# A change to a kernel

A Trainium2 kernel in raw Bass. Each change is traced through the code before it is run; then its result is given, and at the end why.

## The inputs

From the reference program:

~~~python
kernel_name = 'mk_decoder_postln_d4_seqx_r4_43de13'
~~~

The reference program's inputs, by name, type and shape:

~~~text
x: float32 [2, 1024, 256]
ctx_1024: float32 [2, 154, 256]
mask_1xSxS2_ff0: float32 [1, 1024, 154]
L0_attn_Wq: float32 [256, 256]
L0_attn_Wk: float32 [256, 256]
L0_attn_Wv: float32 [256, 256]
L0_attn_Wb: float32 [256, 4]
L0_attn_conv_q: float32 [256, 1, 4]
L0_attn_conv_k: float32 [256, 1, 4]
L0_attn_conv_v: float32 [256, 1, 4]
L0_attn_g: float32 [64]
L0_attn_Wo: float32 [256, 256]
L0_xattn_Wq: float32 [256, 256]
L0_xattn_bq: float32 [256]
L0_xattn_Wk: float32 [256, 16]
L0_xattn_bk: float32 [16]
L0_xattn_Wv: float32 [256, 16]
L0_xattn_bv: float32 [16]
L0_xattn_Wo: float32 [256, 256]
L0_xattn_bo: float32 [256]
L0_ffn_index_b: int32 [512]
L0_ffn_index_t: int32 [512]
L0_ffn_sw1: float32 [128, 256]
L0_ffn_sb1: float32 [128]
L0_ffn_sw2: float32 [128, 256]
L0_ffn_sb2: float32 [128]
L0_ffn_sw3: float32 [256, 128]
L0_ffn_sb3: float32 [256]
L0_ffn_s_ln_g: float32 [128]
L0_ffn_s_ln_b: float32 [128]
L0_ffn_sg_w: float32 [1, 256]
L0_ffn_sg_b: float32 [1]
L0_ffn_eg_w: float32 [8, 256]
L0_ffn_eg_b: float32 [8]
L0_ffn_exp_bias: float32 [8]
L0_ffn_ew1: float32 [8, 128, 256]
L0_ffn_eb1: float32 [8, 128]
L0_ffn_ew2: float32 [8, 128, 256]
L0_ffn_eb2: float32 [8, 128]
L0_ffn_ew3: float32 [8, 256, 128]
L0_ffn_eb3: float32 [8, 256]
L0_ffn_sel_ln_g: float32 [128]
L0_ffn_sel_ln_b: float32 [128]
L1_attn_W_dq: float32 [256, 64]
L1_attn_W_uq: float32 [64, 256]
L1_attn_q_ln_g: float32 [64]
L1_attn_q_ln_b: float32 [64]
L1_attn_W_dkv: float32 [256, 64]
L1_attn_W_ukv: float32 [64, 512]
L1_attn_kv_ln_g: float32 [64]
L1_attn_kv_ln_b: float32 [64]
L1_attn_W_o: float32 [256, 256]
L1_xattn_kernel_q: float32 [1, 1, 256, 256]
L1_xattn_kernel_k: float32 [1, 1, 256, 256]
L1_xattn_kernel_v: float32 [1, 1, 256, 256]
L1_xattn_bias_q: float32 [256]
L1_xattn_bias_k: float32 [256]
L1_xattn_bias_v: float32 [256]
L1_ffn_w_gate: float32 [1024, 256]
L1_ffn_w_up: float32 [1024, 256]
L1_ffn_w_down: float32 [256, 1024]
L2_attn_W_qkv: float32 [768, 256]
L2_attn_W_out: float32 [256, 256]
L2_xattn_Wq: float32 [256, 256]
L2_xattn_bq: float32 [256]
L2_xattn_Wk: float32 [256, 256]
L2_xattn_bk: float32 [256]
L2_xattn_Wv: float32 [256, 256]
L2_xattn_bv: float32 [256]
L2_xattn_Wo: float32 [256, 256]
L2_xattn_bo: float32 [256]
L2_ffn_wqkv: float32 [2, 256, 1536]
L2_ffn_q_scale: float32 [2, 64]
L2_ffn_k_scale: float32 [2, 64]
L2_ffn_wo: float32 [2, 512, 256]
L2_ffn_ln_g: float32 [2, 256]
L2_ffn_ln_b: float32 [2, 256]
L2_ffn_w1: float32 [2, 256, 1364]
L2_ffn_b1: float32 [2, 1364]
L2_ffn_w2: float32 [2, 682, 256]
L2_ffn_b2: float32 [2, 256]
L3_attn_W_in: float32 [256, 1024]
L3_attn_conv_w: float32 [512, 1, 4]
L3_attn_conv_b: float32 [512]
L3_attn_W_out: float32 [512, 256]
L3_xattn_Wq: float32 [256, 256]
L3_xattn_bq: float32 [256]
L3_xattn_Wkv: float32 [256, 512]
L3_xattn_bkv: float32 [512]
L3_xattn_Wo: float32 [256, 256]
L3_xattn_bo: float32 [256]
L3_ffn_Wg: float32 [8, 256]
L3_ffn_W1: float32 [8, 256, 1024]
L3_ffn_b1: float32 [8, 1024]
L3_ffn_W2: float32 [8, 1024, 256]
L3_ffn_b2: float32 [8, 256]
~~~

## The kernel

This version passes the check below. Parts that the changes do not touch are left out, as marked.

~~~python
from contextlib import ExitStack, contextmanager
import numpy as np
import concourse.bass as bass
from concourse import mybir
F32 = mybir.dt.float32
BF16 = mybir.dt.bfloat16
I32 = mybir.dt.int32
U32 = mybir.dt.uint32
ALU = mybir.AluOpType
ACT = mybir.ActivationFunctionType
AX = mybir.AxisListType.X
P = 128
B = 2
S = 1024
D = 256
DC = D // P
TOK = B * S
NT = TOK // P
BLK = 512
NB = TOK // BLK
TPB = BLK // P
# ... lines 22 to 34 left out
    sems = {n: nc.alloc_semaphore(f"{n}_{nc.next_id()}") for n in names}
# ... lines 36 to 38 left out
def sbuf(es, nc, name, shape, dt=F32):
    return es.enter_context(nc.sbuf_tensor(f"{name}_{nc.next_id()}", shape, dt))
# ... lines 41 to 55 left out
        def _(sp):
            sp.dma_start(K.XT[0][:], w["xT"]).then_inc(s["loaded"], 16)
            sp.dma_start(K.ctxT[:], w["ctxT"]).then_inc(K.late, 16)
            sp.dma_start(K.Xtok[:], w["xtok"]).then_inc(K.late, 16)
            sp.wait_ge(s["loaded"], 16 * (1 + len(K.ahead)))
        @block.scalar
        def _(act):
            for dst, src in K.ahead:
                act.dma_start(dst, src).then_inc(s["loaded"], 16)
# ... lines 65 to 89 left out
def finish(nc, K, wt, src, n_k, bias=None, relu=False):
# ... lines 91 to 100 left out
        def _(sp):
            for dst, src in K.ahead:
                sp.dma_start(dst, src).then_inc(K.late, 16)
# ... lines 104 to 155 left out
        def _(pool):
            for t in range(NT) if bias is not None else ():
                pool.tensor_tensor(K.Xtok[:, t, :], K.Xtok[:, t, :], bias, ALU.add).then_inc(s["biased"], 1)
# ... lines 159 to 179 left out
    K.cur = 1 - K.cur
# ... lines 181 to 186 left out
        summed = lambda t: K.bank[2 + t % 4][:, 0:D]
        @block.sync
        def _(sp):
            for dst, src in K.ahead:
                sp.dma_start(dst, src).then_inc(K.late, 16)
# ... lines 192 to 269 left out
    K.cur = 1 - K.cur
def project(nc, K, es, n_m, n_k, wt, src, evac_act, evac_dve, n_blk=NB, loads=(), late=(), width=lambda j: BLK):
# ... lines 272 to 275 left out
        def _(sp):
            for dst, srcd in loads:
                sp.dma_start(dst, srcd).then_inc(s["loaded"], 16)
            for dst, srcd in late:
                sp.dma_start(dst, srcd).then_inc(K.late, 16)
# ... lines 281 to 315 left out
        def _(act):
            for dst, src in pairs[1::2]:
                act.dma_start(dst, src).then_inc(s["loaded"], 16)
# ... lines 319 to 321 left out
        def _(sp):
            sp.wait_ge(K.late, K.late_count)
def copy_to(dst, bias=None, relu=False):
# ... lines 325 to 327 left out
        return act.activation(dst(m, j), src, ACT.Relu if relu else ACT.Identity, bias=bias(m))
# ... lines 329 to 367 left out
        Wq, Wk, Wv, _, bq, bk, bv, _ = early_single(K)
# ... lines 369 to 383 left out
def ctx_values(nc, K, V, Wv, bias_row, relu, live=True):
# ... lines 385 to 414 left out
        Wq, Wk, Wv, _, bq, bk, bv, _ = early_single(K)
# ... lines 416 to 431 left out
            def _(sp):
                issue_ffn_weights(sp, K, w)
# ... lines 434 to 442 left out
            def _(act):
                for n in range(2 * NB):
                    act.wait_ge(s["done"], n + 1)
                    j, kt = divmod(n, 2)
                    act.activation(ST[:, kt, j * BLK:(j + 1) * BLK], K.bank[n][:], ACT.Relu, scale=float(D) ** -0.5).then_inc(s["relued"], 1)
# ... lines 448 to 456 left out
HD = D // HEADS
# ... lines 458 to 463 left out
GROUPS = ((0, 1, 2), (4, 5, 6), (3, 7))
# ... lines 465 to 467 left out
def inner(ap, n):
    return ap.unsqueeze(2).broadcast_to((ap.shape[0], ap.shape[1], n))
def cross_attention(nc, K, w, pre, scale, alibi=None, late=()):
    with ExitStack() as es:
        Wq, Wk, Wv, Wo, bq, bk, bv, bo = early_cross(K)
        OT = sbuf(es, nc, "OT", [P, DC, TOK])
        with ExitStack() as inside:
# ... lines 475 to 532 left out
            with phase(nc, K.sems, names) as (block, s):
# ... lines 534 to 600 left out
                def _(dve):
                    def minima(n, g):
                        heads = GROUPS[g]
# ... lines 604 to 698 left out
def L2_xattn(nc, K, w):
    with ExitStack() as es:
# ... lines 701 to 711 left out
        scale = float(D) ** -0.5
# ... lines 713 to 717 left out
            def _(pool):
                pool.memset(PT[:, :, 1, :], 0.0).then_inc(s["zeroed"], 1)
# ... lines 720 to 799 left out
        def _(sp):
            for dst, src in K.ahead:
                sp.dma_start(dst, src).then_inc(K.late, 16)
# ... lines 803 to 832 left out
    K.cur = 1 - K.cur
TAPS = 4
L3A_M = 4
def L3_attn_layout(i):
    cw = np.asarray(i["L3_attn_conv_w"]).reshape(4, P, TAPS).transpose(1, 0, 2)
    return {"L3a_Win": rows(i["L3_attn_W_in"]), "L3a_cw": np.ascontiguousarray(cw), "L3a_cb": cols(i["L3_attn_conv_b"]),
            "L3a_Wout": rows(i["L3_attn_W_out"])}
def L3_attn(nc, K, w):
    with ExitStack() as es:
        Wout = sbuf(es, nc, "Wout", [P, L3A_M, D])
        Y = sbuf(es, nc, "Y", [P, L3A_M, TOK])
        with ExitStack() as inside:
            Win, cw, cb = early_L3_attn(K)
            H = sbuf(inside, nc, "H", [P, L3A_M, B, TAPS - 1 + S])
            sg, ss = (sbuf(inside, nc, n, [P, 2, BLK]) for n in ("sigmoid", "sigmoid_of_conv"))
            acc = sbuf(inside, nc, "conv", [P, 2, BLK])
# ... lines 849 to 851 left out
            with phase(nc, K.sems, "padded done gated h_done conv_done silu_gated silu_done") as (block, s):
                @block.sync
                def _(sp):
                    sp.dma_start(Wout[:], w["L3a_Wout"]).then_inc(K.late, 16)
                N = len(steps)
                @block.tensor
                def _(pe):
                    for n, (m, j) in enumerate(steps):
                        if n >= 4:
                            pe.wait_ge(s["h_done"], n - 3)
                        for part in range(2):
                            for k in range(DC):
                                col = (part * L3A_M + m) * P
# ... lines 865 to 881 left out
                def _(pool):
                    pool.memset(H[:, :, :, 0:TAPS - 1], 0.0).then_inc(s["padded"], 1)
                    for n, (m, j) in enumerate(steps):
                        pool.wait_ge(s["silu_gated"], n + 1)
                        pool.tensor_tensor(Y[:, m, j * BLK:(j + 1) * BLK], acc[:, n % 2, :], ss[:, n % 2, :], ALU.mult).then_inc(s["silu_done"], 1)
# ... lines 887 to 926 left out
        def _(pool):
            pool.iota(ints[:], pattern=[[1, n]], base=0, channel_multiplier=0).then_inc(s["counted"], 1)
        @block.vector
        def _(dve):
            dve.wait_ge(s["counted"], 1)
            dve.tensor_copy(dst, ints[:])
def L3_ffn(nc, K, w):
    xT = K.XT[K.cur]
# ... lines 935 to 937 left out
    with ExitStack() as es:
# ... lines 939 to 948 left out
        GT = 4
        names = "gathered0 gathered1 gathered2 gathered3 stats_done std_done normed"
        with ExitStack() as inside, phase(nc, K.sems, names) as (block, s):
# ... lines 952 to 954 left out
            groups = [range(k, k + GT) for k in range(0, NT, GT)]
# ... lines 956 to 987 left out
            def _(act):
                for k in range(len(groups)):
                    act.wait_ge(s["stats_done"], k + 1)
                    v = st[:, k * GT:(k + 1) * GT]
                    act.activation(v[:, :, 8:9], v[:, :, 1:2], ACT.Sqrt, bias=K.eps[:, 0:1]).then_inc(s["std_done"], 1)
# ... lines 993 to 1010 left out
        at = sbuf(es, nc, "top_index", [P, NT, 8], U32)
        atf = sbuf(es, nc, "top_index_f", [P, NT, 8])
        one = sbuf(es, nc, "one_hot", [P, 2, NT, EXPERTS])
# ... lines 1014 to 1035 left out
            def _(pool):
                pool.iota(ints[:], pattern=[[1, P]], base=0, channel_multiplier=0).then_inc(s["counted"], 1)
                pool.iota(token_ints[:, 0], pattern=[[1, NT]], base=0, channel_multiplier=0).then_inc(s["counted"], 1)
                pool.iota(token_ints[:, 1], pattern=[[0, NT]], base=0, channel_multiplier=1).then_inc(s["counted"], 1)
# ... lines 1040 to 1290 left out
    K.held = ExitStack()
    K.held_W = [sbuf(K.held, nc, f"W{n}", [P, INNER * D // P]) for n in "gud"]
# ... lines 1293 to 1295 left out
def L1_ffn(nc, K, w):
    xT = K.XT[K.cur]
# ... lines 1298 to 1303 left out
            def _(sp):
                issue_ffn_weights(sp, K, w)
    W = K.held_W
    with ExitStack() as es:
# ... lines 1308 to 1390 left out
                def _(pool):
                    pool.memset(minus_round[:], -ROUND).then_inc(s["constant"], 1)
                    pool.memset(plus_round[:], ROUND).then_inc(s["constant"], 1)
# ... lines 1394 to 1396 left out
        both = lambda b: K.psum[:, b:b + 2, :].rearrange("p c n -> p (c n)")
        names = "gate_done up_done silu_done h_done unit_done scale_done stepped hq_done turned turned_out down_done down_out"
        with phase(nc, K.sems, names) as (block, s):
            big = sbuf(es, nc, "h_big", [P, 2])
            unit, inv, out_scale = (sbuf(es, nc, n, [P, 4]) for n in ("h_unit", "h_inverse", "out_scale"))
            G = sbuf(es, nc, "gate", [P, 2, INNER])
# ... lines 1403 to 1515 left out
    K.held = None
# ... lines 1517 to 1519 left out
def L2_attn(nc, K, w):
    xT = K.XT[K.cur]
# ... lines 1522 to 1541 left out
                def _(sp):
                    sp.dma_start(Wo[:], w["L2a_Wo"]).then_inc(K.late, 16)
# ... lines 1544 to 1683 left out
def feature_ln(nc, K, J, n, halves_, src, dst, g, b):
    with ExitStack() as es, phase(nc, K.sems, "mean_done centred squared var_done std_done normed out") as (block, s):
        sq = sbuf(es, nc, "squares", [P, 2, halves_, BLK])
# ... lines 1687 to 1746 left out
def feature_ln_rows(nc, K, J, n, halves_, src, dst, g, b, late=()):
    K.late_count += 16 * len(late)
    with ExitStack() as es, phase(nc, K.sems, "prepared mean_done centred squared var_done std_done recip_done spread normed out") as (block, s):
        sq = sbuf(es, nc, "squares", [P, 2, halves_, BLK])
# ... lines 1751 to 1753 left out
        def _(sp):
            for dst, src_ in late:
                sp.dma_start(dst, src_).then_inc(K.late, 16)
        @block.gpsimd
        def _(pool):
            pool.memset(std[:], 0.0).then_inc(s["prepared"], 1)
            pool.memset(wide[:], 0.0).then_inc(s["prepared"], 1)
            pool.wait_ge(s["prepared"], 2)
            pool.tensor_copy(wide[:, n - 1:n], J[:, 0:1]).then_inc(s["prepared"], 1)
# ... lines 1763 to 1821 left out
    turned = np.roll(np.arange(D).reshape(DC, P), P // 2, axis=1).ravel()
# ... lines 1823 to 1828 left out
def L1_attn_values(nc, K, cT, ukv, V):
    with phase(nc, K.sems, "zeroed done act_out dve_out") as (block, s):
        heads = lambda ap, par: ap.rearrange("p c (g two d) -> p c g two d", two=2, d=HD)[:, :, :, par, :]
        product = lambda t: K.bank[t % 8][:, 0:D].rearrange("p (c k) -> p c k", c=DC)
        @block.gpsimd
        def _(pool):
            for par in range(2):
                pool.memset(V[:, par].rearrange("p c t k -> p (c t k)"), 0.0).then_inc(s["zeroed"], 1)
        @block.tensor
        def _(pe):
            for t in range(NT):
                if t >= 8:
                    pe.wait_ge(s["act_out"] if t % 2 == 0 else s["dve_out"], (t - 8) // 2 + 1)
                pe.matmul(K.bank[t % 8][:, 0:D], cT[:, t * P:(t + 1) * P], ukv[:, D:2 * D], start=True, stop=True).then_inc(s["done"], 1)
# ... lines 1843 to 1856 left out
def L1_attn(nc, K, w):
    xT = K.XT[K.cur]
    QT_ = S // P
    OT = K.XT[1 - K.cur]
    with ExitStack() as es:
        Wo = sbuf(es, nc, "Wo", [P, DC, D])
        with ExitStack() as inside:
# ... lines 1864 to 1866 left out
            masked = sbuf(inside, nc, "masked", [P, P], BF16)
            sign = sbuf(inside, nc, "sign", [P, HPC])
            scale = float(HD) ** -0.5
# ... lines 1870 to 1884 left out
                    def _(dve):
                        dve.tensor_scalar(masked[:], K.above[:], -1.0, None, ALU.mult)
                        dve.tensor_scalar(sign[:], K.head_rows[:], -scale, None, ALU.mult)
# ... lines 1888 to 1912 left out
            with phase(nc, K.sems, names) as (block, s):
# ... lines 1914 to 1917 left out
                def _(pool):
                    def spread_queries(u):
# ... lines 1920 to 1922 left out
                        t0 = b * S + q * P
# ... lines 1924 to 1997 left out
                def _(dve):
                    def recip(u):
# ... lines 2000 to 2003 left out
                    def output(u):
                        c, b, q = units[u]
                        dve.wait_ge(s["rt_out"], u + 1)
                        t0 = b * S + q * P
# ... lines 2008 to 2081 left out
        def _(act):
            for t in range(0, NT, 2):
                act.wait_ge(s["turned"], t + 1)
                act.activation(xo[:, :, t * P:(t + 1) * P], K.bank[t % 8][:, 0:D].rearrange("p (c k) -> p c k", c=2), ACT.Copy).then_inc(s["act_out"], 1)
        @block.vector
        def _(dve):
            for t in range(1, NT, 2):
                dve.wait_ge(s["turned"], t + 1)
                dve.tensor_copy(xo[:, :, t * P:(t + 1) * P], K.bank[t % 8][:, 0:D].rearrange("p (c k) -> p c k", c=2)).then_inc(s["dve_out"], 1)
def L0_ffn(nc, K, w):
    xT = K.XT[K.cur]
# ... lines 2093 to 2095 left out
    with ExitStack() as es:
# ... lines 2097 to 2103 left out
        G = sbuf(es, nc, "gates", [P, PT4, L0E + 1])
        home = sbuf(es, nc, "home_row", [P, NT], U32)
        number_experts(nc, K, es, num[:], L0E)
        with ExitStack() as inn:
# ... lines 2108 to 2119 left out
            with ExitStack() as ix, phase(nc, K.sems, "loaded rows_out counted index_done picked turned out") as (block, s):
# ... lines 2121 to 2180 left out
                def _(act):
                    for q in range(PT4):
                        act.wait_ge(s["turned"], q + 1)
                        act.activation(XmT[:, :, q * P:(q + 1) * P], K.bank[q][:, 0:D].rearrange("p (c k) -> p c k", c=2), ACT.Copy).then_inc(s["out"], 1)
            arrive(nc, K)
            with ExitStack() as up, phase(nc, K.sems, "done silu_done z_done") as (block, s):
# ... lines 2187 to 2200 left out
                def _(act):
                    for n in range(NJ):
# ... lines 2203 to 2205 left out
                        act.activation(sl[:, n % 2, :], K.bank[2 * (n % 4)][:], ACT.Silu, bias=b1[:, expert(n):expert(n) + 1]).then_inc(s["silu_done"], 1)
                @block.vector
                def _(dve):
                    for n in range(NJ):
                        dve.wait_ge(s["silu_done"], n + 1)
                        dve.scalar_tensor_tensor(out=Z[:, n, :], in0=K.bank[2 * (n % 4) + 1][:], scalar=b2[:, expert(n):expert(n) + 1], in1=sl[:, n % 2, :],
                                                 op0=ALU.add, op1=ALU.mult).then_inc(s["z_done"], 1)
            ln = lambda v: lambda n: v[:, 0:1] if n < L0E else v[:, 1:2]
            feature_ln_rows(nc, K, J[:], NJ, 1, lambda n, h: Z[:, n, :], lambda n, h: Z[:, n, :], ln(lng), ln(lnb))
            with ExitStack() as gt, phase(nc, K.sems, "scored biased sigma_done ready weights_done") as (block, s):
# ... lines 2216 to 2222 left out
                def _(pe):
                    for q in range(PT4):
                        for k in range(DC):
                            ins = pe.matmul(K.bank[0][:, q * 16:q * 16 + L0E + 1], XmT[:, k, q * P:(q + 1) * P], Wg[:, k, :], start=(k == 0), stop=(k == DC - 1))
                    ins.then_inc(s["scored"], 1)
# ... lines 2228 to 2255 left out
                def _(act):
                    act.wait_ge(s["biased"], 1)
                    act.activation(sc[:], sc[:], ACT.Sigmoid).then_inc(s["sigma_done"], 1)
                    act.wait_ge(s["ready"], 1)
                    act.activation(d[:, 1:3, :], d[:, 1:3, :], ACT.Sigmoid).then_inc(s["weights_done"], 1)
        acc = sbuf(es, nc, "acc", [P, PT4, D])
        st = sbuf(es, nc, "ln_stats", [P, PT4, 9])
        with ExitStack() as gt, phase(nc, K.sems, "turned turned_out bias_done bias_out done added stats_done std_done stored") as (block, s):
# ... lines 2264 to 2280 left out
            def _(act):
                act.wait_ge(s["turned"], 1)
                act.activation(gT[:], K.bank[0][0:L0E + 1, :], ACT.Copy).then_inc(s["turned_out"], 1)
                act.wait_ge(s["stats_done"], 1)
                act.activation(st[:, :, 8:9], st[:, :, 1:2], ACT.Sqrt, bias=K.eps[:, 0:1]).then_inc(s["std_done"], 1)
            @block.vector
            def _(dve):
                for q in range(PT4):
                    dve.wait_ge(s["bias_done"], q + 1)
                    dve.tensor_tensor(acc[:, q, :], K.bank[1][:, 0:D], Xm[:, q, :], ALU.add).then_inc(s["bias_out"], 1)
# ... lines 2291 to 2306 left out
                for q in range(PT4):
                    ins = dve.tensor_scalar(acc[:, q, :], acc[:, q, :], st[:, q, 0:1], st[:, q, 8:9], ALU.subtract, ALU.mult)
                ins.then_inc(s["added"], 1)
            @block.sync
            def _(sp):
                sp.wait_ge(s["added"], PT4 * (L0E + 1) + 1)
                sp.dma_start(pool_of_rows[TOK:TOK + PICKED].rearrange("(q p) d -> p q d", p=P), acc[:]).then_inc(s["stored"], 16)
                sp.wait_ge(s["stored"], 16)
        finish(nc, K, lambda k, t: W3[:, L0E * D:(L0E + 1) * D], lambda k, t: Z[:, L0E + 1 + t // TPB, (t % TPB) * P:(t % TPB + 1) * P], 1, bias=sb3[:])
        with phase(nc, K.sems, "stored gathered") as (block, s):
            @block.sync
            def _(sp):
                sp.dma_start(pool_of_rows[0:TOK].rearrange("(t p) d -> p t d", p=P), K.Xtok[:]).then_inc(s["stored"], 16)
# ... lines 2320 to 2327 left out
L0H = 4
CH = 64
NCH = TOK // CH
def L0_attn_layout(i):
    g = lambda n: np.asarray(i["L0_attn_" + n])
    cw = np.stack([g(n).reshape(DC, P, 4).transpose(1, 0, 2) for n in ("conv_q", "conv_k", "conv_v")], axis=1)
    return {"L0a_W": rows(np.concatenate([g("Wq"), g("Wk"), g("Wv")], axis=1)), "L0a_Wb": rows(g("Wb")), "L0a_cw": np.ascontiguousarray(cw),
            "L0a_g": np.tile(g("g"), L0H), "L0a_Wo": rows(g("Wo"))}
def L0_attn(nc, K, w):
    xT = K.XT[K.cur]
    with ExitStack() as es:
# ... lines 2339 to 2341 left out
        with ExitStack() as q_life:
            QK = sbuf(q_life, nc, "q_k_tokens", [P, NT, 2 * D])
            KV = sbuf(q_life, nc, "beta_k_v", [P, NT, 2 * D])
            beta = sbuf(q_life, nc, "beta", [P, NT, L0H])
            LEVELS = 6
            masks = sbuf(q_life, nc, "masks", [P, LEVELS + 1, P])
            with ExitStack() as inn:
# ... lines 2349 to 2359 stand in the diff
                    @block.sync
                    def _(sp):
                        sp.dma_start(g4[:], spread(w["L0a_g"])).then_inc(K.late, 16)
                        sp.dma_start(Wo[:], w["L0a_Wo"]).then_inc(K.late, 16)
                    @block.gpsimd
                    def _(pool):
                        pool.memset(raw[:, :, 0:TAPS - 1], 0.0).then_inc(s["padded"], 1)
                        n = 0
                        pool.memset(masks[:], 1.0).then_inc(s["masked"], 1)
                        for lv in range(LEVELS + 1):
# ... lines 2370 to 2374 left out
                            for cmp_base, pat, mul in (
# ... lines 2376 to 2379 left out
                                pool.wait_ge(s["masked"], n)
                                pool.affine_select(out=v, in_=v, compare_op=ALU.is_ge, fill=0.0, base=cmp_base, pattern=pat,
                                                   channel_multiplier=mul).then_inc(s["masked"], 1)
                    @block.tensor
                    def _(pe):
                        def projection(r):
                            x, c, b = runs[r]
                            for i in range(2):
                                n = 2 * r + i
                                if n >= 4:
                                    pe.wait_ge(s["raw_out"], n - 3)
                                for k in range(DC):
                                    ins = pe.matmul(K.bank[n % 4][:], W[:, k, x * D + c * P:x * D + (c + 1) * P],
                                                    xT[:, k, b * S + i * BLK:b * S + (i + 1) * BLK], start=(k == 0), stop=(k == DC - 1))
                                ins.then_inc(s["done"], 1)
                        projection(0)
# ... lines 2396 to 2408 stand in the diff
                        def take(m):
                            x, c, b = runs[m // 2]
                            t0 = b * (S // P) + (m % 2) * TPB
# ... lines 2412 to 2432 stand in the diff
                    @block.vector
                    def _(dve):
# ... lines 2435 to 2498 stand in the diff
                kT = sbuf(inn, nc, "kT", [P, 2, 2 * DC * P])
                E = sbuf(inn, nc, "E_T", [P, 2, LAST, GT, CH])
                M, MT, X = (sbuf(inn, nc, n, [P, 2, GT, CH]) for n in ("M", "M_T", "X"))
                cmask = sbuf(inn, nc, "masks_in_chunk", [P, LEVELS + 2, CH])
                halves = (slice(0, CH), slice(CH, P))
                all_of = lambda i: middle(cmask[:, i, :], GT)
# ... lines 2505 to 2511 stand in the diff
                    @block.gpsimd
                    def _(pool):
# ... lines 2514 to 2523 stand in the diff
                                pe.transpose(K.bank[t % 2][:, c * P:(c + 1) * P], QK[:, t, D + c * P:D + (c + 1) * P], K.ident[:])
                                ins = pe.transpose(K.bank[t % 2][:, (2 + c) * P:(3 + c) * P], KV[:, t, c * P:(c + 1) * P], K.ident[:])
                            ins.then_inc(s["k_turned"], 1)
                        def a_products(u, i):
                            t = u * GT + i
                            pe.wait_ge(s["k_out"], t + 1)
                            k_, kb = (lambda c: kT[:, t % 2, c * P:(c + 1) * P]), (lambda c: kT[:, t % 2, (2 + c) * P:(3 + c) * P])
# ... lines 2531 to 2534 left out
                            ins.then_inc(a_done[u], 1)
                        def chunk_products(u, to, held, moved):
                            for i in range(GT):
# ... lines 2538 to 2540 left out
                        order = [(u, i) for u in range(2) for i in range(GT)]
# ... lines 2542 to 2546 left out
                        for lv in range(1, LEVELS):
                            for u in range(2):
                                pe.wait_ge(m_ready[u], lv)
                                chunk_products(u, 0, E[:, u, lv - 1], M[:, u]).then_inc(x_done[u], 1)
                            for u in range(2):
                                pe.wait_ge(x_out[u], lv)
                                chunk_products(u, 1, MT[:, u], X[:, u])
# ... lines 2554 to 2564 stand in the diff
                                if lv >= 2:
                                    act.wait_ge(y_done[u], lv - 1)
# ... lines 2567 to 2572 stand in the diff
                            dve.tensor_tensor(MT[:, u], tiles_of(u, 1), all_of(0), ALU.mult)
                            dve.tensor_tensor(M[:, u], tiles_of(u, 2), all_of(LEVELS), ALU.mult).then_inc(cut[u], 1)
                            dve.tensor_tensor(E[:, u, 0], tiles_of(u, 1), all_of(1), ALU.mult)
                            dve.wait_ge(cut[u], 1)
                            dve.tensor_tensor(MT[:, u], unit, MT[:, u], ALU.subtract)
# ... lines 2578 to 2587 left out
                        for u in range(2):
                            dve.tensor_scalar(X[:, u], unit, -2.0, None, ALU.mult).then_inc(s["doubled"], 1)
                        for u in range(2):
                            dve.wait_ge(m_ready[u], LEVELS)
                            dve.wait_ge(s["doubled"], u + 1)
                            dve.scalar_tensor_tensor(out=TT[:, u * GT:(u + 1) * GT, :], in0=MT[:, u], scalar=3.0, in1=X[:, u], op0=ALU.mult, op1=ALU.add)
            sums = sbuf(q_life, nc, "chunk_sums", [P, 2 * DC, NCH])
            with ExitStack() as inn, phase(nc, K.sems, "step wu_done wu_out prod_done summed rows_out turned") as (block, s):
# ... lines 2596 to 2600 left out
                def _(pool):
                    pool.memset(pick[:], 1.0).then_inc(s["step"], 1)
                    pool.wait_ge(s["step"], 1)
                    pool.affine_select(out=pick[:], in_=pick[:], compare_op=ALU.is_ge, fill=0.0, base=0, pattern=[[-CH, 2]], channel_multiplier=1).then_inc(s["step"], 1)
                    pool.wait_ge(s["step"], 2)
                    pool.affine_select(out=pick[:], in_=pick[:], compare_op=ALU.is_ge, fill=0.0, base=CH - 1, pattern=[[CH, 2]], channel_multiplier=-1).then_inc(s["step"], 1)
# ... lines 2607 to 2612 stand in the diff
                        if t >= 2:
                            pe.wait_ge(s["wu_out"], t - 1)
                        for own in (slice(0, CH), slice(CH, P)):
                            ins = pe.matmul(K.bank[t % 2][own, :], TT[own, t, :], KV[own, t, :], start=True, stop=True, skip_group_check=True)
# ... lines 2617 to 2620 left out
                    for t in range(NT):
# ... lines 2622 to 2624 left out
                        pe.matmul(K.bank[2][0:NCH, :], wide[:, NCH - 2 - 2 * t:2 * NCH - 2 - 2 * t], prod[:, t % 2, :], start=(t == 0), stop=(t == NT - 1)).then_inc(s["summed"], 1)
                    pe.wait_ge(s["rows_out"], 1)
                    for c in range(2 * DC):
                        ins = pe.transpose(K.bank[3][:, c * NCH:(c + 1) * NCH], by_chunk[:, c * P:(c + 1) * P], K.ident[0:NCH, 0:NCH])
                    ins.then_inc(s["turned"], 1)
                @block.scalar
                def _(act):
                    for t in range(NT):
                        act.wait_ge(s["wu_done"], t + 1)
                        act.activation(KV[:, t, :], K.bank[t % 2][:], ACT.Copy).then_inc(s["wu_out"], 1)
                @block.vector
                def _(dve):
                    for t in range(NT):
                        dve.wait_ge(s["wu_out"], t + 1)
                        if t >= 2:
                            dve.wait_ge(s["summed"], t - 1)
                        dve.tensor_tensor(prod[:, t % 2, :].rearrange("p (a d) -> p a d", a=2), middle(QK[:, t, D:2 * D], 2),
                                          KV[:, t, :].rearrange("p (a d) -> p a d", a=2), ALU.mult).then_inc(s["prod_done"], 1)
                    dve.wait_ge(s["summed"], NT)
# ... lines 2644 to 2648 left out
            diag = sbuf(q_life, nc, "diagonal", [NCH, D])
            sel = sbuf(q_life, nc, "chunk_select", [NCH, TOK])
            rowm = sbuf(q_life, nc, "first_rows", [P, B])
# ... lines 2652 to 2675 left out
                def _(pe):
                    pe.wait_ge(s["scanned"], 1)
                    for c in range(DC):
                        ins = pe.transpose(K.bank[0][0:NCH, c * P:(c + 1) * P], dC[:, c, :], K.ident[:])
                    ins.then_inc(s["turned"], 1)
            arrive(nc, K)
            with ExitStack() as inn, phase(nc, K.sems, "d_done o_done squared summed root scaled o_normed turned out") as (block, s):
                tmp = sbuf(inn, nc, "tmp", [P, 2, D])
                dot = sbuf(inn, nc, "dot", [P, NT])
                sq = sbuf(inn, nc, "squares", [P, 2, D])
# ... lines 2686 to 2701 left out
                def _(dve):
# ... lines 2703 to 2716 left out
                    for t in range(NT):
                        dve.wait_ge(s["squared"], t + 1)
                        dve.reduce_sum(ms[:, t, :], sq[:, t % 2, :].rearrange("p (h d) -> p h d", h=L0H), AX).then_inc(s["summed"], 1)
                    dve.wait_ge(s["root"], 1)
                    dve.reciprocal(ms[:], ms[:])
                    dve.drain()
                    for t in range(NT):
                        v = O[:, t, :].rearrange("p (h d) -> p h d", h=L0H)
                        dve.tensor_tensor(v, v, inner(ms[:, t, :], D // L0H), ALU.mult).then_inc(s["scaled"], 1)
                @block.gpsimd
                def _(pool):
                    for t in range(NT):
                        pool.wait_ge(s["scaled"], t + 1)
                        pool.tensor_tensor(O[:, t, :], O[:, t, :], g4[:], ALU.mult).then_inc(s["o_normed"], 1)
                @block.scalar
                def _(act):
                    for t in range(NT):
                        act.wait_ge(s["o_done"], t + 1)
                        if t >= 2:
                            act.wait_ge(s["summed"], t - 1)
                        act.activation(sq[:, t % 2, :], O[:, t, :], ACT.Square).then_inc(s["squared"], 1)
                    act.wait_ge(s["summed"], NT)
                    act.activation(ms[:], ms[:], ACT.Sqrt, scale=1.0 / (D // L0H), bias=K.eps[:, 0:1]).then_inc(s["root"], 1)
                    for t in range(NT):
                        act.wait_ge(s["turned"], t + 1)
                        act.activation(OT[:, :, t * P:(t + 1) * P], K.bank[4 + t % 4][:, 0:D].rearrange("p (c k) -> p c k", c=2), ACT.Copy).then_inc(s["out"], 1)
        finish(nc, K, lambda k, t: Wo[:, k, :], tile_of_block(OT), DC)
L2D = 2
LH, LHD = 8, 64
LM = LH * LHD // P
HIDP = 6 * P
# ... lines 2748 to 2750 left out
def xpos_tables():
# ... lines 2752 to 2759 left out
    scale = np.power(base[None, :], power[:, None], dtype=f)
    scale = np.concatenate([scale, scale], axis=1)
# ... lines 2762 to 2770 left out
        two = lambda a, axis: np.concatenate([pad(a[..., :L2HID], axis, HIDP), pad(a[..., L2HID:], axis, HIDP)], axis=axis)
# ... lines 2772 to 2781 left out
        def _(act):
            act.activation(sh[:, 0, 1:], v[:, 0], ACT.Copy)
        @block.vector
        def _(dve):
            dve.tensor_copy(sh[:, 1, 1:], v[:, 1])
def local_qkv(nc, K, tile_of, W, tab, QT, KT, V):
# ... lines 2788 to 2791 left out
    with ExitStack() as es, phase(nc, K.sems, "done squared ss_done root_done clamped r_ready crossed added normed turned t_out v_done v_out") as (block, s):
        sq = sbuf(es, nc, "squares", [P, 2, LH, LHD])
        t1, t2 = (sbuf(es, nc, n, [P, DEEP, LH, LHD]) for n in ("straight", "crossed"))
        r = sbuf(es, nc, "norm", [P, DEEP, LH])
        heads = lambda v: v.rearrange("p (h d) -> p h d", h=LH)
# ... lines 2797 to 2850 left out
        def _(dve):
            for n in range(N):
                raw = heads(raw_bank(n))
# ... lines 2854 to 2876 left out
def local_attention(nc, K, b, QT, KT, V, window_mask, OT):
    NTB = S // P
    HALVES = LM // 2
    with ExitStack() as es, phase(nc, K.sems, "scored min_done exp_done recip_done normed turned pt_out_even pt_out_odd pv_done out") as (block, s):
# ... lines 2881 to 2944 left out
        def _(dve):
# ... lines 2946 to 2952 left out
            def recip(t, G):
# ... lines 2954 to 2990 left out
        def _(act):
            def exps(t, G):
# ... lines 2993 to 2996 left out
                for hh in range(2):
                    act.wait_ge(s["min_done"], 2 * (HALVES * t + G) + hh + 1)
                    for g in pairs_of(G):
                        h = 2 * g + hh
                        c0 = (g % 2) * 2 * P
                        act.activation(Pr[:, t % 2, h, ks], K.bank[2 * G + hh][:, c0 + ks.start:c0 + ks.stop], ACT.Exp, bias=stat[:, t % 2, 0, h:h + 1],
                                       scale=-1.0, accum_out=stat[:, t % 2, 1, h:h + 1]).then_inc(s["exp_done"], 1)
# ... lines 3004 to 3016 left out
def add_residual(nc, K, n_k, wt, src, bias, old, new, late=()):
# ... lines 3018 to 3021 left out
        def _(sp):
            for dst, src_ in late:
                sp.dma_start(dst, src_).then_inc(K.late, 16)
        @block.tensor
        def _(pe):
            for n, (h, j) in enumerate(steps):
                for k in range(n_k):
                    ins = pe.matmul(K.bank[n][:], wt(k, h), src(k, j), start=(k == 0), stop=(k == n_k - 1))
                ins.then_inc(s["done"], 1)
# ... lines 3031 to 3039 left out
def L2_ffn(nc, K, w):
    x0, x1 = K.XT[K.cur], K.XT[1 - K.cur]
    with ExitStack() as es:
# ... lines 3043 to 3050 left out
            def _(sp):
                for l in range(L2D):
                    sp.dma_start(ln_of[:, l, 0], w[f"L2f{l}_g"]).then_inc(K.late, 16)
                    sp.dma_start(ln_of[:, l, 1], w[f"L2f{l}_b"]).then_inc(K.late, 16)
            @block.vector
            def _(dve):
                dve.tensor_scalar(J[:], J[:], 0.5, None, ALU.mult)
                for i, mask in enumerate((K.below, K.above, K.below, K.above)):
                    dve.tensor_scalar(wm[:, i * P:(i + 1) * P], mask[:], -1.0, None, ALU.mult)
                dve.memset(sh[:, :, 0:1], 0.0)
        h_of = lambda X: lambda k, j: X[:, 0, j * BLK:(j + 1) * BLK] if k == 0 else sh[:, j // 2, (j % 2) * BLK:(j % 2) * BLK + BLK]
        for l in range(L2D):
            X = x0 if l == 0 else x1
# ... lines 3064 to 3076 left out
                        def _(sp):
                            sp.dma_start(Wo[:], w[pre + "Wo"]).then_inc(K.late, 16)
                        @block.vector
                        def _(dve):
                            dve.tensor_scalar(sc[:, 0:2, :], sc[:, 0:2, :], -QK_SCALE, None, ALU.mult)
                            dve.drain()
                            for i in range(4):
                                dve.tensor_tensor(tab[:, i], tab[:, i], middle(sc[:, i, :], S // P), ALU.mult)
# ... lines 3085 to 3092 left out
            with ExitStack() as ff:
                W2 = sbuf(ff, nc, "W2", [P, HIDP // P, D])
                b2 = sbuf(ff, nc, "b2", [P, DC])
                GT = sbuf(ff, nc, "GT", [P, HIDP // P, TOK])
# ... lines 3097 to 3126 left out
                        def _(dve):
                            for n, (m, j) in enumerate(steps):
                                dve.wait_ge(s["gelu_done"], n + 1)
                                dve.scalar_tensor_tensor(out=GT[:, m, j * BLK:(j + 1) * BLK], in0=K.bank[2 * (n % 4)][:], scalar=b1[:, m:m + 1],
                                                         in1=ge[:, n % 2, :], op0=ALU.add, op1=ALU.mult).then_inc(s["out"], 1)
# ... lines 3132 to 3136 left out
                        def _(dve):
                            dve.tensor_tensor(x1[:, 0, :], x1[:, 0, :], x0[:, 0, :], ALU.add)
                        @block.gpsimd
                        def _(pool):
                            pool.tensor_tensor(x1[:, 1, :], x1[:, 1, :], x0[:, 1, :], ALU.add)
# ... lines 3142 to 3144 left out
        K = Fixed()
        K.sems, K.cur = [], 0
        K.out, K.stored = out, nc.alloc_semaphore("stored")
        K.late, K.late_count = nc.alloc_semaphore("late_weights"), 0
        K.held = None
        K.XT = [sbuf(es, nc, f"XT{i}", [P, DC, TOK])[:] for i in range(2)]
        K.Xtok = sbuf(es, nc, "Xtok", [P, NT, D])
        K.ctxT = sbuf(es, nc, "ctxT", [P, DC, B, 256])
        K.ones = sbuf(es, nc, "ones", [P, 8 * P])
        K.ident = sbuf(es, nc, "ident", [P, P])
        K.identb = sbuf(es, nc, "identb", [P, P], BF16)
        K.causal_T = sbuf(es, nc, "causal_T", [P, P])
        K.head_cols = sbuf(es, nc, "head_cols", [P, 8, P])
        K.head_rows = sbuf(es, nc, "head_rows", [P, 8])
        K.above = sbuf(es, nc, "above", [P, P], BF16)
        K.below = sbuf(es, nc, "below", [P, P], BF16)
        K.live_keys = sbuf(es, nc, "live_keys", [P, 1])
        K.eps = sbuf(es, nc, "eps", [P, 1])
        K.psum = es.enter_context(nc.psum_tensor("psum", [P, 8, BLK], F32))
        K.bank = [K.psum[:, i, :] for i in range(8)]
# ... lines 3165 to 3188 left out
                def _(sp):
                    sp.dma_start(out.rearrange("b (t p) d -> p (b t) d", p=P), K.Xtok[:]).then_inc(K.stored, 16)
                    sp.wait_ge(K.stored, 16)
# ... lines 3192 to 3215 left out
~~~

## The check

Each version is built for the chip and then run in the instruction-level simulator with its race detector on. The run must end, and the outputs must be finite and agree with the reference within bounds. A version can fail by a data race, a semaphore race, a deadlock, NaN or inf, wrong values, a read of memory that it has not written, or a refusal by the build. The simulator fills memory that was never written with NaN and refuses most reads of bytes that still belong to an earlier tile. The race detector takes semaphore waits and drains, with what follows from them, as order. Queue order serves between TensorE's matmuls and transposes, except in the row-tile case below; on another engine it does not order a compute instruction's write after an earlier compute instruction's read, whatever the distance. It also counts as data races, when nothing orders them, two engines on one PSUM bank and 32-partition quadrant, reads included; two matmuls from different row tiles of one tiling mode into one bank and quadrant; and two Pool instructions in which different Q7 cores both read or both write the same 16 partitions, the cores being counted from each operand's start partition. A wait on an engine's compute instruction covers its earlier compute instructions. Most reads of SBUF or PSUM bytes last written under another tensor's name are refused, padding included.

## Change 1, to the kernel above

~~~diff
--- before.py
+++ after.py
@@ -2349,11 +2349,9 @@
                 W, Wb, cw = early_L0_attn(K)
                 raw = sbuf(inn, nc, "raw", [P, 2, TAPS - 1 + S])
                 act_T = sbuf(inn, nc, "act_T", [P, 4, BLK])
-                acc = sbuf(inn, nc, "conv", [P, 2, BLK])
-                sq = sbuf(inn, nc, "squares", [P, 2, 2 * P])
-                nrm = sbuf(inn, nc, "norm", [P, 2, L0H])
+                acc = sbuf(inn, nc, "conv", [P, 3, BLK])
                 K.late_count += 16 * 2
-                names = "padded done raw_out conv_done silu_done turned tok_out masked"
+                names = "padded done raw_out tap0_done conv_done silu_done turned tok_out masked beta_done"
                 with phase(nc, K.sems, names) as (block, s):
                     runs = [(x, c, b) for x in range(3) for c in range(DC) for b in range(B)]
                     NR = len(runs)
@@ -2396,13 +2394,18 @@
                         for r in range(NR):
                             if r + 1 < NR:
                                 projection(r + 1)
+                            if r == 0:
+                                for t in range(NT):
+                                    for k in range(DC):
+                                        ins = pe.matmul(K.bank[7][:, t * L0H:(t + 1) * L0H], xT[:, k, t * P:(t + 1) * P], Wb[:, k, :], start=(k == 0), stop=(k == DC - 1))
+                                ins.then_inc(s["beta_done"], 1)
                             for i in range(2):
                                 n = 2 * r + i
                                 pe.wait_ge(s["silu_done"], n + 1)
-                                if n >= 4:
-                                    pe.wait_ge(s["tok_out"], n - 3)
+                                if n >= 3:
+                                    pe.wait_ge(s["tok_out"], n - 2)
                                 for t in range(TPB):
-                                    ins = pe.transpose(K.bank[4 + n % 4][:, t * P:(t + 1) * P], act_T[:, n % 4, t * P:(t + 1) * P], K.ident[:])
+                                    ins = pe.transpose(K.bank[4 + n % 3][:, t * P:(t + 1) * P], act_T[:, n % 4, t * P:(t + 1) * P], K.ident[:])
                                 ins.then_inc(s["turned"], 1)
                     @block.scalar
                     def _(act):
@@ -2412,21 +2415,26 @@
                             act.wait_ge(s["turned"], m + 1)
                             dst = (QK, QK, KV)[x]
                             col = (0, D, D)[x] + c * P
-                            act.activation(dst[:, t0:t0 + TPB, col:col + P], K.bank[4 + m % 4][:].rearrange("p (t k) -> p t k", t=TPB), ACT.Copy).then_inc(s["tok_out"], 1)
+                            act.activation(dst[:, t0:t0 + TPB, col:col + P], K.bank[4 + m % 3][:].rearrange("p (t k) -> p t k", t=TPB), ACT.Copy).then_inc(s["tok_out"], 1)
                         act.wait_ge(s["padded"], 1)
                         for n in range(2 * NR + 2):
                             if n < 2 * NR:
                                 r, i = divmod(n, 2)
+                                x, c, b = runs[r]
                                 act.wait_ge(s["done"], n + 1)
                                 if r >= 2:
                                     act.wait_ge(s["conv_done"], 2 * (r - 1))
                                 act.activation(raw[:, r % 2, TAPS - 1 + i * BLK:TAPS - 1 + (i + 1) * BLK], K.bank[n % 4][:], ACT.Copy).then_inc(s["raw_out"], 1)
+                                act.wait_ge(s["raw_out"], n + 1)
+                                if n >= 3:
+                                    act.wait_ge(s["silu_done"], n - 2)
+                                act.activation(acc[:, n % 3, :], raw[:, r % 2, i * BLK:(i + 1) * BLK], ACT.Copy, scale=cw[:, x, c, 0:1]).then_inc(s["tap0_done"], 1)
                             if n >= 2:
                                 m = n - 2
                                 act.wait_ge(s["conv_done"], m + 1)
                                 if m >= 4:
                                     act.wait_ge(s["turned"], m - 3)
-                                act.activation(act_T[:, m % 4, :], acc[:, m % 2, :], ACT.Silu).then_inc(s["silu_done"], 1)
+                                act.activation(act_T[:, m % 4, :], acc[:, m % 3, :], ACT.Silu).then_inc(s["silu_done"], 1)
                                 if m >= 1:
                                     take(m - 1)
                         take(2 * NR - 1)
@@ -2435,64 +2443,17 @@
                         for n in range(2 * NR):
                             r, i = divmod(n, 2)
                             x, c, b = runs[r]
-                            dve.wait_ge(s["raw_out"], n + 1)
-                            if n >= 2:
-                                dve.wait_ge(s["silu_done"], n - 1)
-                            a = acc[:, n % 2, :]
-                            dve.tensor_scalar(a, raw[:, r % 2, i * BLK:(i + 1) * BLK], cw[:, x, c, 0:1], None, ALU.mult)
+                            dve.wait_ge(s["tap0_done"], n + 1)
+                            a = acc[:, n % 3, :]
                             for tap in range(1, TAPS):
-                                dve.drain()
+                                if tap > 1:
+                                    dve.drain()
                                 ins = dve.scalar_tensor_tensor(out=a, in0=raw[:, r % 2, i * BLK + tap:(i + 1) * BLK + tap], scalar=cw[:, x, c, tap:tap + 1],
                                                                in1=a, op0=ALU.mult, op1=ALU.add)
                             ins.then_inc(s["conv_done"], 1)
-                with phase(nc, K.sems, "done") as (block, s):
-                    @block.tensor
-                    def _(pe):
-                        for t in range(NT):
-                            for k in range(DC):
-                                ins = pe.matmul(K.bank[0][:, t * L0H:(t + 1) * L0H], xT[:, k, t * P:(t + 1) * P], Wb[:, k, :], start=(k == 0), stop=(k == DC - 1))
-                        ins.then_inc(s["done"], 1)
-                    @block.scalar
-                    def _(act):
-                        act.wait_ge(s["done"], 1)
-                        act.activation(beta[:], K.bank[0][:, 0:NT * L0H].rearrange("p (t h) -> p t h", h=L0H), ACT.Sigmoid)
-                with ExitStack() as nn, phase(nc, K.sems, "squared summed root recip") as (block, s):
-                    heads = lambda v: v.rearrange("p (h d) -> p h d", h=L0H)
-                    sq2 = sbuf(nn, nc, "squares", [P, 2, 2 * D])
-                    nr = sbuf(nn, nc, "norms", [P, NT, 2 * L0H])
-                    @block.scalar
-                    def _(act):
-                        for t in range(NT):
-                            if t >= 2:
-                                act.wait_ge(s["summed"], t - 1)
-                            act.activation(sq2[:, t % 2, :], QK[:, t, :], ACT.Square).then_inc(s["squared"], 1)
-                        act.wait_ge(s["summed"], NT)
-                        act.activation(nr[:], nr[:], ACT.Sqrt).then_inc(s["root"], 1)
-                    @block.vector
-                    def _(dve):
-                        for t in range(NT):
-                            dve.wait_ge(s["squared"], t + 1)
-                            dve.reduce_sum(nr[:, t, :], sq2[:, t % 2, :].rearrange("p (h d) -> p h d", h=2 * L0H), AX).then_inc(s["summed"], 1)
-                        dve.wait_ge(s["root"], 1)
-                        dve.reciprocal(nr[:], nr[:])
-                        dve.drain()
-                        dve.sem_inc(s["recip"], 1)
-                        for t in range(NT):
-                            v = heads(QK[:, t, D:2 * D])
-                            dve.tensor_tensor(v, v, inner(nr[:, t, L0H:], D // L0H), ALU.mult)
-                        dve.drain()
-                        for t in range(NT):
-                            dve.tensor_tensor(heads(KV[:, t, 0:D]), heads(QK[:, t, D:2 * D]), inner(beta[:, t, :], D // L0H), ALU.mult)
-                    @block.gpsimd
-                    def _(pool):
-                        for t in range(NT):
-                            v = heads(KV[:, t, D:2 * D])
-                            pool.tensor_tensor(v, v, inner(beta[:, t, :], D // L0H), ALU.mult)
-                        pool.wait_ge(s["recip"], 1)
-                        for t in range(NT):
-                            v = heads(QK[:, t, 0:D])
-                            pool.tensor_tensor(v, v, inner(nr[:, t, 0:L0H], D // L0H), ALU.mult)
             TT = sbuf(q_life, nc, "T_transposed", [P, NT, CH])
+            heads = lambda v: v.rearrange("p (h d) -> p h d", h=L0H)
+            nr = sbuf(q_life, nc, "norms", [P, NT, 2 * L0H])
             with ExitStack() as inn:
                 GT = NT // 2
                 LAST = LEVELS - 1
@@ -2505,7 +2466,10 @@
                 unit = all_of(LEVELS + 1)
                 part = lambda u, i: K.bank[2 + 3 * u + i]
                 tiles_of = lambda u, i: part(u, i)[:].rearrange("p (t k) -> p t k", t=GT)
-                names = "k_turned k_out masks_cut a_done0 a_done1 cut0 cut1 m_ready0 m_ready1 x_done0 x_done1 x_out0 x_out1 y_done0 y_done1 doubled"
+                sq2 = X[:].rearrange("p u t k -> p u (t k)")
+                GRP = 4
+                groups = [range(a, a + GRP) for a in range(0, NT, GRP)]
+                names = "beta_out squared summed root recip k_normed k_ready k_turned k_out masks_cut a_done0 a_done1 cut0 cut1 m_ready0 m_ready1 x_done0 x_done1 x_out0 x_out1 y_done0 y_done1 doubled"
                 with phase(nc, K.sems, names) as (block, s):
                     a_done, m_ready, x_done = (s["a_done0"], s["a_done1"]), (s["m_ready0"], s["m_ready1"]), (s["x_done0"], s["x_done1"])
                     x_out, y_done, cut = (s["x_out0"], s["x_out1"]), (s["y_done0"], s["y_done1"]), (s["cut0"], s["cut1"])
@@ -2514,10 +2478,17 @@
                         for own in halves:
                             pool.tensor_copy(cmask[own, 0:LEVELS + 1, :], masks[own, :, own]).then_inc(s["masks_cut"], 1)
                             pool.tensor_copy(cmask[own, LEVELS + 1, :], K.ident[own, own]).then_inc(s["masks_cut"], 1)
+                        pool.wait_ge(s["masks_cut"], 4)
+                        pool.wait_ge(s["beta_out"], 1)
+                        pool.wait_ge(s["k_ready"], NT)
+                        for t in range(NT):
+                            v = heads(KV[:, t, D:2 * D])
+                            pool.tensor_tensor(v, v, inner(beta[:, t, :], D // L0H), ALU.mult)
                     @block.tensor
                     def _(pe):
                         def a_of(u, i):
                             t = u * GT + i
+                            pe.wait_ge(s["k_ready"], t + 1)
                             if t >= 2:
                                 pe.wait_ge(s["k_out"], t - 1)
                             for c in range(DC):
@@ -2554,11 +2525,30 @@
                                 chunk_products(u, 2, X[:, u], MT[:, u]).then_inc(y_done[u], 1)
                     @block.scalar
                     def _(act):
-                        for t in range(NT):
-                            act.wait_ge(s["k_turned"], t + 1)
-                            if t >= 2:
-                                act.wait_ge(a_done[(t - 2) // GT], (t - 2) % GT + 1)
-                            act.activation(kT[:, t % 2, :], K.bank[t % 2][:], ACT.Copy).then_inc(s["k_out"], 1)
+                        def squares(g):
+                            for t in groups[g]:
+                                if t >= 2:
+                                    act.wait_ge(s["summed"], t - 1)
+                                act.activation(sq2[:, t % 2, :], QK[:, t, :], ACT.Square).then_inc(s["squared"], 1)
+                        def root(g):
+                            a = groups[g]
+                            act.wait_ge(s["summed"], a.stop)
+                            act.activation(nr[:, a.start:a.stop, :], nr[:, a.start:a.stop, :], ACT.Sqrt).then_inc(s["root"], 1)
+                        def turned_keys(g):
+                            for t in groups[g]:
+                                act.wait_ge(s["k_turned"], t + 1)
+                                if t >= 2:
+                                    act.wait_ge(a_done[(t - 2) // GT], (t - 2) % GT + 1)
+                                act.activation(kT[:, t % 2, :], K.bank[t % 2][:], ACT.Copy).then_inc(s["k_out"], 1)
+                        act.activation(beta[:], K.bank[7][:, 0:NT * L0H].rearrange("p (t h) -> p t h", h=L0H), ACT.Sigmoid).then_inc(s["beta_out"], 1)
+                        squares(0)
+                        for g in range(len(groups)):
+                            if g + 1 < len(groups):
+                                squares(g + 1)
+                            root(g)
+                            if g >= 1:
+                                turned_keys(g - 1)
+                        turned_keys(len(groups) - 1)
                         for lv in range(1, LEVELS):
                             for u in range(2):
                                 act.wait_ge(x_done[u], lv)
@@ -2567,6 +2557,27 @@
                                 act.activation(X[:, u], tiles_of(u, 0), ACT.Copy).then_inc(x_out[u], 1)
                     @block.vector
                     def _(dve):
+                        def sums_of(g):
+                            for t in groups[g]:
+                                dve.wait_ge(s["squared"], t + 1)
+                                dve.reduce_sum(nr[:, t, :], sq2[:, t % 2, :].rearrange("p (h d) -> p h d", h=2 * L0H), AX).then_inc(s["summed"], 1)
+                        def scale_keys(g):
+                            a = groups[g]
+                            dve.wait_ge(s["root"], g + 1)
+                            dve.reciprocal(nr[:, a.start:a.stop, :], nr[:, a.start:a.stop, :]).then_inc(s["recip"], 1)
+                            dve.wait_ge(s["recip"], g + 1)
+                            for t in a:
+                                v = heads(QK[:, t, D:2 * D])
+                                dve.tensor_tensor(v, v, inner(nr[:, t, L0H:], D // L0H), ALU.mult).then_inc(s["k_normed"], 1)
+                            for t in a:
+                                dve.wait_ge(s["k_normed"], t + 1)
+                                dve.tensor_tensor(heads(KV[:, t, 0:D]), heads(QK[:, t, D:2 * D]), inner(beta[:, t, :], D // L0H), ALU.mult).then_inc(s["k_ready"], 1)
+                        sums_of(0)
+                        dve.wait_ge(s["beta_out"], 1)
+                        for g in range(len(groups)):
+                            if g + 1 < len(groups):
+                                sums_of(g + 1)
+                            scale_keys(g)
                         dve.wait_ge(s["masks_cut"], 4)
                         for u in range(2):
                             dve.wait_ge(a_done[u], GT)
@@ -2607,6 +2618,9 @@
                     pool.memset(wide[:], 0.0).then_inc(s["step"], 1)
                     pool.wait_ge(s["step"], 4)
                     pool.tensor_copy(wide[:, NCH - 2:NCH], pick[:]).then_inc(s["step"], 1)
+                    for t in range(NT):
+                        v = heads(QK[:, t, 0:D])
+                        pool.tensor_tensor(v, v, inner(nr[:, t, 0:L0H], D // L0H), ALU.mult)
                 @block.tensor
                 def _(pe):
                     def products(t):
~~~

### Trace

1. The hunks, in order.
 - H1: `acc` grows to `[P, 3, BLK]`; `sq` and `nrm` go; semaphores `tap0_done` and `beta_done` are new.
 - H2 (PE): beta matmuls go into bank 7 at r == 0; the transposes use banks 4..6, `n % 3`.
 - H3 (ACT): `take` reads `4 + m % 3`; ACT computes tap 0 into `acc[:, n % 3]`; Silu reads `m % 3`.
 - H4 (DVE): tap 0 goes; the beta phase and the norm phase are removed; `heads` and `nr` move to `q_life`.
 - H5: `sq2` becomes a view of `X`; `groups` and seven more semaphores are added.
 - H6: Pool scales the V half of KV; PE waits on `k_ready`; ACT and DVE interleave squares, roots, scaling and the kT copies in groups of 4.
 - H7: Pool scales the Q half of QK in the following phase.

2. Space. `acc` goes from 4096 to 6144 bytes; `sq` (2·256·4 = 2048) and `nrm` (32) go, so the first scope shrinks by 32 bytes. `nr` is 16·8·4 = 512 bytes and now lives through `q_life`. The full total cannot be formed because several allocations are left out. The growth is small.

3. Transpose banks. PE at n waits `tok_out >= n - 2`, which is take(n-3), the previous user of bank 4 + n%3. For n = 3 that is take(0), and for n = 23 it is 21, take(20). ACT runs take(n-3) in its iteration n, before silu(n) in iteration n+2, which PE also needs. No cycle arises there. PE's projection(r+1) needs at most `raw_out >= 2r`, while ACT's take(N-3) in iteration N has raw_out at N+1. This closes too.

4. Can `acc` be overwritten too early? ACT's tap 0 for n = 3 writes slot 0 after `silu_done >= 1`, so silu(0) has finished reading. Silu(0) itself followed `conv_done >= 1`, so DVE's accesses to slot 0 are complete. For n = 23, slot 2, the wait is 21, silu(20), issued in iteration 22. ACT therefore never waits on its own future instruction. In iteration n, silu uses slot (n-2)%3 and tap 0 uses n%3, which differ.

5. `raw`. Tap 0 at i = 1 reads columns 512..1023. Columns 512..514 come from the i = 0 copy and the rest from its own copy. ACT waits `raw_out >= n + 1` first, so the same-engine read after write is ordered. Columns 0..2 come from Pool's memset, after `padded`. ACT reads `raw` now as well, so does its rewrite at run r follow its own read at run r-2? The rewrite waits `conv_done >= 2 * (r - 1)`. The convolutions of r-2 waited `tap0_done`, so the ACT read is complete through that chain. DVE gets raw and padding through `tap0_done`, since ACT passed both waits before it.

6. DVE's first tap has no drain. Its in-place operand was written by ACT and covered by `tap0_done >= n + 1`. The preceding DVE instruction works on another slot, and taps 2 and 3 keep their drains. A per-partition scale operand on ACT is legal: the Trainium skill, in "ScalarE: Activation LUTs", allows scale as a `[128,1]` pointer operand. The weight `cw[:, x, c, 0:1]` is the scalar DVE used before.

7. Beta matmuls. Each t runs k = 0 with start, then k = 1, before the next t opens, in columns 4t..4t+3. A later start clears bits of finished groups only and leaves data ("PSUM — Partial Sum Buffer": bits are cleared, not data). Transposes no longer touch bank 7. Nobody waits on `beta_done`. The reader is ACT in the next phase, so the question is whether the phase end orders it. The phase body is left out. Within the first phase, though, the matmuls precede transpose 0 on PE, whose `turned` increment ACT waits on in take(0). A wait on an engine's compute instruction covers its earlier compute instructions, so the read is ordered regardless.

8. Bank 7 is also `part(1, 2)`. PE writes it from u = 1, t = 8, or at the earliest after some `a_of`. Every `a_of` waits `k_ready >= t + 1`. DVE increments `k_ready` only after `beta_out >= 1`, which ACT's Sigmoid raises on completion. No collision and no overwrite.

9. `sq2` is `X` as [P, 2, 512], matching a QK row of 512. ACT writes slot t%2 after `summed >= t - 1`, the reduce of t-2. DVE reads after `squared >= t + 1`. Later ACT writes `X[:, u]`, after root(3) waited `summed >= 16`. DVE's final writes to X follow `m_ready`, behind PE work which waited `k_ready`, so DVE's reduces are covered. The tensor name is the same, so there is no stale-name read.

10. `nr`. Reduce of t = 0..3, `summed` 4, ACT square root in place, `root` 1, reciprocal, `recip >= 1`, then use. Group 3: `summed` 16, `root` 4, `recip` 4. All same-engine reads after writes have waits. The in-place key scaling writes QK's K half, which ACT's squares read; root(g) comes after squares(g) on ACT, and its increment covers them. The product into `KV[:, t, 0:D]` waits `k_normed >= t + 1`. `take` placed V at D:2D, so the K half is fresh and disjoint.

11. Deadlock among the groups. ACT: beta, squares 0, squares 1, root 0, squares 2, root 1, turned 0, squares 3, root 2, turned 1, root 3, turned 2, turned 3. DVE: sums 0, sums 1, scale 0, sums 2, scale 1, sums 3, scale 2, scale 3. Squares 2 at t = 11 needs `summed` 10, hence scale 0, hence root 0, already issued. Squares 3 needs scale 1, hence root 1, also earlier. The PE order lines are left out, but `a_of(t)` waits `k_out >= t - 1`, limiting its lead over the copies. If PE holds a_of(4) before the products of 3, it needs `k_ready` 5, from root 1, which precedes turned 0. For a_of(8), `k_ready` 9 needs root 2, before turned 1. For a_of(12), root 3 precedes turned 2. No cycle.

12. Pool. The `cmask` copies start at partitions 0 and 64, and the cores of those at 64 differ from those of full-width operations; `pool.wait_ge(s["masks_cut"], 4)` meets all four increments first. Then beta is covered by `beta_out`. The V half has no other user printed in this phase: PE transposes only `KV[:, t, c*P:...]` with c < 2. Pool touches SBUF only.

13. The Q scaling in the next phase writes columns 0:D of QK. DVE's products there read `QK[:, t, D:2 * D]`, PE's matmuls read TT, KV, `wide` and `prod`. Bytes are disjoint. The ACT squares of the earlier phase have read Q already: Pool's wait `k_ready >= NT` in that phase covers root 4 and all squares, and also the last reciprocals of `nr`. The preceding wide and pick operations are on other tensors. Later users of Q are in later phases. Those scalings carry no increment, just as the removed norm phase ended with uncounted Pool scalings. Whether the phase end completes them is in unprinted lines, though the removed beta phase's uncounted Sigmoid depended on exactly that for its reader in the next phase, and that version passes.

14. Weighing: no fault was found. The riskiest new access is ACT's Sigmoid read of bank 7 beside PE's later writes to that bank, closed by `dve.wait_ge(s["beta_out"], 1)` before any `k_ready`. Next is the reuse of `X` for squares, closed by `summed`. The residual risk lies in left-out lines: the phase end, the PE order and the total space. The forecast is a pass.

Verdict before the run: it passes the check (chance of passing: 87 in 100).

### Result

The version passed the check. It also gave the right result on a Trainium2 chip.

## Why change 1 passed

A near version failed with a data race:

~~~text
RaceCondition: Serialization hazard (Pool instruction with Q7 core 0 reading SBUF partitions 64-79 then Pool instruction with Q7 core 4 reading SBUF partitions 64-79): the earlier instruction is Pool instruction #46 and engine Pool is only synchronized with Pool instructions through #42 when the current instruction issues; two Q7 cores both reading, or both writing, the same 16 SBUF partitions at the same time can corrupt data and hang the Pool engine (seen on trn2 hardware). Make the Pool engine wait for the earlier instruction's completion before it issues the current one.
Earlier instruction:
[cut]
~~~

From that version to this one:

~~~diff
--- before.py
+++ after.py
@@ -2479,4 +2479,5 @@
                             pool.tensor_copy(cmask[own, 0:LEVELS + 1, :], masks[own, :, own]).then_inc(s["masks_cut"], 1)
                             pool.tensor_copy(cmask[own, LEVELS + 1, :], K.ident[own, own]).then_inc(s["masks_cut"], 1)
+                        pool.wait_ge(s["masks_cut"], 4)
                         pool.wait_ge(s["beta_out"], 1)
                         pool.wait_ge(s["k_ready"], NT)
~~~

The easiest place to break is the Pool queue. The copies `cmask[own, ...]` from `masks[own, :, own]` and `K.ident[own, own]` run with `own` at partitions 0 to 63, then 64 to 127. Cores are counted from the operand's start partition, so in the second pair core 0 reads partitions 64 to 79. The new scaling of `heads(KV[:, t, D:2 * D])` starts at partition 0, so there core 4 reads 64 to 79.

The near version differs only by lacking `pool.wait_ge(s["masks_cut"], 4)`. Its message gives exactly this pair of cores and partitions: #46, synchronised only through #42. The earlier instruction is likely one of the two copies that start at partition 64, since its text is cut.

The other Pool waits do not help. `beta_out` comes from ACT. `k_ready` comes from DVE, which waits `masks_cut` only after every `scale_keys`. The fourth increment of `masks_cut` exists only when all four copies have completed, so the wait orders them before the first scaling.

The deciding rule is in the message and in the check's statement: two Q7 cores that both read the same 16 partitions need a wait or an explicit drain, even on different tensors. The skill page on GPSIMD agrees that consecutive Pool instructions are no barrier between cores.

The trace in hindsight. The forecast was right. Step 12 decided it: it set the half-width copies' cores against those of full-width operations and closed the clash with `pool.wait_ge(s["masks_cut"], 4)`. Step 14 nevertheless ranked the Sigmoid read of bank 7 as riskiest and did not list the Pool wait.

Step 9 is loose at "DVE's final writes to X follow `m_ready`". The `dve.tensor_scalar(X[:, u], unit, -2.0, None, ALU.mult)` stands before `dve.wait_ge(m_ready[u], LEVELS)`. Its order after the reduces also follows from `dve.wait_ge(a_done[u], GT)`, behind PE's `k_ready` waits.

Steps 11 and 13 rested partly on left-out lines, the PE order and the phase end. Step 2 formed no total. The pass settles those doubts for the build and the simulator, and the chip run gave the right result.

To carry over. When full-width Pool instructions are added behind Pool copies that start at partition 64, check for a wait on those copies' own completion. A wait on another engine's semaphore serves only if that engine's increment came behind the copies' completion, by its own wait or through what follows from other waits and drains.
